# A change to a kernel

A Trainium2 kernel in raw Bass. Each change is traced through the code before it is run; then its result is given, and at the end why.

## The inputs

From the reference program:

~~~python
kernel_name = 'mk_adj_preln_d2_adj_r2_a82a8f'
~~~

The reference program's inputs, by name, type and shape:

~~~text
x: float32 [4096, 256]
adj: float32 [4096, 4096]
L0_gnn_ptr: int32 [33]
L0_gnn_Wq: float32 [256, 256]
L0_gnn_bq: float32 [256]
L0_gnn_Wk: float32 [256, 256]
L0_gnn_bk: float32 [256]
L0_gnn_Wv: float32 [256, 256]
L0_gnn_bv: float32 [256]
L1_gnn_W: float32 [256, 256]
~~~

## The kernel

This version passes the check below. Parts that the changes do not touch are left out, as marked.

~~~python
import math
import concourse.bass as bass
from concourse import mybir
from contextlib import ExitStack
from dataclasses import dataclass
F32 = mybir.dt.float32
BF16 = mybir.dt.bfloat16
F32R = mybir.dt.float32r
I32 = mybir.dt.int32
ALU = mybir.AluOpType
ACT = mybir.ActivationFunctionType
AX = mybir.AxisListType
P = 128
LN_EPS = 1e-5
FAR = -1.0e6
EPS = 1e-10
CLIP = 1.0 - 1e-7
FURTHEST = math.atanh(1.0 - 2.0 ** -23)
TINY_ARG = 0.25
PUSHED_OUT = 1.0e30
UPPER_BANK = (5, 0)
FINISH_FUNCTIONS = [(ACT.Sqrt, "squares", "roots"), (ACT.Ln, 5, 5), (ACT.Tanh, 1, 3)]
FINISH_CHUNKS = (1, 2, 4)
FIRST_BATCH = 24
@dataclass
class Step:
    n: object
    m: object
    par: int
    mp: int
    def plus(self, d):
        over = (self.par + d) // 2
        return Step(self.n + d, self.m + over, (self.par + d) % 2, (self.mp + over) % 2)
    def tile(self, half):
        return self.m + half * self.par
def step_at(n):
    return Step(n, n // 2, n % 2, (n // 2) % 2)
def graph_layers_kernel(nc, x, adj, ptr, Wq, bq, Wk, bk, Wv, bv, W, out):
    N, D = x.shape
    T = N // P
    HT = T // 2
    KD = D // P
    CH = 512
    BPC = CH // P
    NG = N // CH
    HALF = N // 2
    HC = HALF // CH
    NPTR = ptr.shape[0]
    QD = 4
    RB = P // QD
    QC = N // QD
    NQ = 4
    CC = QC // NQ
    KB = CC // RB
    PAIRS = HT // 2
    BATCH_END = (PAIRS // 2, PAIRS)
    XW = D + 2
    HALFWAY = HT // 2
# ... lines 59 to 64 stand in the diff
    adj_t = adj.rearrange("(t p) n -> t p n", p=P)
    adj_q = adj.rearrange("(t s r) (a f) -> t a r s f", s=QD, r=RB, a=QD)
    out_g = out.rearrange("(g j p) d -> g p j d", p=P, j=BPC)
    ctx = ExitStack()
    with ctx:
        def sb(name, shape, dt=F32):
            return ctx.enter_context(nc.sbuf_tensor(name, shape, dt))
        def sem(name):
            return ctx.enter_context(nc.semaphore(name))
        x1_dram = nc.dram_tensor("x1_scratch", [N, XW], F32, kind="Internal").ap()
        x1_pairs = x1_dram.rearrange("(i j p) d -> i p j d", j=2, p=P)[:, :, :, 0:D]
        x1_halves = x1_dram.rearrange("(h s p) d -> s p h d", p=P, h=2)
        x1_norms = x1_dram.rearrange("(a m u c) d -> a m c u d", a=QD, m=PAIRS, u=QD)
        w1 = sb("w1", [P, KD, D])
        bqk = sb("bqk", [P, 2, KD])
        junk = sb("junk", [P, 4, D], BF16)
        ident = sb("ident", [P, P])
        ident_b = sb("ident_b", [P, P], BF16)
        ones_b = sb("ones_b", [P, P], BF16)
        graph_col = sb("graph_col", [P, T])
        row_no = sb("row_no", [P, T])
        row_no_i = sb("row_no_i", [P, T], I32)
        ptr_i = sb("ptr_i", [P, NPTR], I32)
        ptr_f = sb("ptr_f", [P, NPTR])
        in_upper = sb("in_upper", [P, NPTR])
        below_end = sb("below_end", [P, NPTR])
        borders = sb("borders", [P, HT])
        border_hit = sb("border_hit", [P, HT])
        checks = sb("checks", [P, 4])
        fast = sb("fast", [P, 1], I32)
        ln_eps = sb("ln_eps", [P, 1])
        ones = sb("ones", [P, 1])
        bnst = sb("bnst", [P, BPC, 6])
        mv = sb("mv", [P, BPC, 2])
        rstd = sb("rstd", [P, BPC])
        mx = sb("mx", [P, 8])
        top = sb("top", [P, 1])
        least = sb("least", [P, 1])
        neg_top = sb("neg_top", [P, 2, 2])
        esum = sb("esum", [P, 2, 2, 2])
        tot = sb("tot", [P, 2])
        bn1 = sb("bn1", [P, 2, 6])
        mv1 = sb("mv1", [P, 2, 2])
        point_sq = sb("point_sq", [P, 3, T])
        sq2 = sb("sq2", [P, 8])
        mean_sq = sb("mean_sq", [P, 3, T])
        roots = sb("roots", [P, 3, T])
        alpha = sb("alpha", [P, T])
# ... lines 113 to 177 left out
        adjT_hi = [place(f"adjT_hi{i}", [P, KB, P], "scores", i * KB * P * 4, F32R) for i in range(4)]
        adjT_lo = [place(f"adjT_lo{i}", [P, KB, P], "graph", i * KB * P * 4, F32R) for i in range(2)]
        adjT_lo += [place(f"adjT_lo{2 + i}", [P, KB, P], "values", HT * XW * 4 + i * KB * P * 4, F32R) for i in range(2)]
# ... lines 181 to 189 left out
        BATCH_COLS = [(slice(None), slice(None), slice(first, end)) for first, end in
                      zip((0,) + BATCH_END, BATCH_END)]
# ... lines 192 to 208 left out
        turned = [bank12[:, :], turned_1[:, :], bank34[:, :], turned_3[:, :]]
# ... lines 210 to 215 left out
        s_ident = sem("ident_ready")
# ... lines 217 to 237 left out
        s_beside = sem("adj_upper_rest_in")
        s_adjL = [sem("adj_lower_in0"), sem("adj_lower_in1")]
        s_xt = [sem("x_pair_in0"), sem("x_pair_in1")]
        s_x1_out = sem("x1_stored")
        s_q = sem("queries_staged")
        s_qk = sem("scores_in_psum")
        s_qk_used = sem("scores_read")
        s_seen = sem("waits_carried_for_reduces")
        s_sync_seen = sem("waits_carried_for_addresses")
        s_maxU = sem("upper_maximum_ready")
        s_maxL = sem("lower_maximum_ready")
        s_expB = sem("upper_rest_exp_done")
        s_expU = sem("upper_exp_done")
        s_own = sem("own_exp_done")
        s_own_m = sem("own_exp_masked")
        s_expL = sem("lower_exp_done")
        s_pT_ps = sem("exp_turned")
        s_pT = sem("turned_exp_copied")
        s_pv = sem("group_of_values_summed")
        s_x1 = sem("x1_ready")
        s_cent = sem("centred_ready")
        s_csq = sem("centred_squared")
        s_x1_last = [sem("x1_stored_before_last"), sem("x1_stored_last")]
        s_norms = [sem("norms_back0"), sem("norms_back1")]
        s_beside_norms = sem("norms_of_last_step_copied")
        s_same = sem("same_graph_ready")
        s_pushed = sem("far_part_ready_and_block_pushed_out")
        s_early = sem("early_points_ready")
        s_cT_ps = sem("centred_turned")
        s_cT = sem("centred_copied")
        s_mx_ps = sem("product_in_psum")
        s_mx = sem("product_copied")
        g_adj = sem("general_adj_in")
        g_qk = sem("general_scores_in_psum")
        g_qk_used = sem("general_scores_read")
        g_max = sem("general_maximum_ready")
        g_exp = sem("general_exp_done")
        g_mask = sem("general_exp_masked")
        g_moved = sem("general_products_moved")
        s_f = sem("factor_step")
        s_fa = sem("factor_function")
        s_msq = sem("squares_of_pair_kept")
        s_scale = sem("scales_of_batch_ready")
        s_edge = sem("last_columns_ready")
        s_hi = sem("points_high_ready")
        s_lo = sem("points_low_ready")
        d_adj = [sem("mean_adj_in0"), sem("mean_adj_in1")]
        d_adj_1 = sem("mean_adj_second_tile_in")
        d_adj_3 = sem("mean_adj_fourth_tile_in")
# ... lines 287 to 292 stand in the diff
        d_sq = sem("mean_squares_ready")
        d_v0 = sem("finish_scale_ready")
        d_scaled = sem("mean_scaled")
        s_x1_all = sem("x1_back")
        s_out_first = sem("first_out_groups_ready")
        s_out = sem("last_out_groups_ready")
        s_stored = sem("out_stored")
        def wait(eng, s, value):
            if not isinstance(value, int) or value > 0:
                eng.wait_ge(s, value)
        def always(eng):
            eng.wait_ge(s_ident, 3)
        def steps(eng, step):
            for n in range(4):
                step(step_at(n))
            with eng.Fori(1, HT // 4 - 2) as i:
                for j in range(4):
                    step(Step(4 * i + j, 2 * i + j // 2, j % 2, j // 2))
            for n in range(HT - 8, HT):
                step(step_at(n))
        def mean_tiles(eng, step):
            with eng.Fori(2, T // 2 - 2) as i:
                for par in range(2):
                    step(2 * i + par, par)
            for t in range(T - 4, T):
                step(t, t % 2)
        def is_step(s, value):
            n = s.n if isinstance(s, Step) else s
            return isinstance(n, int) and n == value
        def after(s, value):
            n = s.n if isinstance(s, Step) else s
# ... lines 324 to 329 stand in the diff
            return 16 * (s.n // 2 + 1) if isinstance(s.n, int) else s.n * 8 - 8 * s.par + 16
        block = ctx.enter_context(nc.Block())
        @block.sync
        def _(sp):
            sp.dma_start(ptr_i[:, :], ptr.rearrange("(a k) -> a k", a=1).partition_broadcast(P)).then_inc(s_ptr, 16)
            sp.dma_start(xin[:, 0], x_g[0]).then_inc(s_xin[0], 16)
            for n, w in enumerate((Wq, Wk, Wv)):
                sp.dma_start(w_raw[:, n], w.rearrange("(h p) d -> p h d", p=P)).then_inc(s_w, 16)
            with nc.allow_non_contiguous_dma(reason="biases, one column each"):
                sp.dma_start(bqk[:, 0], bq.rearrange("(h p) -> p h", p=P)).then_inc(s_small, 16)
                sp.dma_start(bqk[:, 1], bk.rearrange("(h p) -> p h", p=P)).then_inc(s_small, 16)
            for j in range(2):
                sp.dma_start(bv_row[:, j], bv.rearrange("(a d) -> a d", a=1).partition_broadcast(P)).then_inc(s_small, 16)
            sp.dma_start(w1[:, :, :], W.rearrange("(k p) d -> p k d", p=P)).then_inc(s_small, 16)
            sp.dma_start(xin[:, 1], x_g[1]).then_inc(s_xin[1], 16)
            def x_group(g, par):
                sp.wait_ge(s_hT_ps, g - 1)
                sp.dma_start(xin[:, par], x_g[g]).then_inc(s_xin[par], 16)
            with sp.Fori(0, (NG - 2) // 2) as i:
                x_group(2 * i + 2, 0)
                x_group(2 * i + 3, 1)
            def x_pair(s):
                wait(sp, s_x1, 2 * s.n - 2)
                sp.dma_start(xt[:, s.par], x_halves[s.tile(HALFWAY)]).then_inc(s_xt[s.par], 16)
            def x1_store(s):
                sp.wait_ge(s_csq, s.n + 1)
                sp.dma_start(x1_halves[s.tile(HALFWAY)], x1[:, :, :]).then_inc(s_x1_out, 16)
            def norms_back(m, stored):
                sp.wait_ge(s_x1_out, 16 * stored)
                for a in range(QD):
                    norms_of(m, a, s_norms[1] if isinstance(m, int) and m >= BATCH_END[0] else s_norms[0])
            def norms_of(m, a, back):
                with nc.allow_non_contiguous_dma(reason="two words of each point"):
                    sp.dma_start(norms_slots[a * RB:(a + 1) * RB, :, m, :], x1_norms[a, m, :, :, D:D + 2])\
                      .then_inc(back, 16)
            def mean_adj(t, to, arrived):
                for a in (0, 2, 1, 3):
                    sp.dma_start(to[a * RB:(a + 1) * RB], adj_q[t, a]).then_inc(arrived, 16)
            sp.wait_ge(s_fast, 1)
            flag = sp.value_load(fast[0:1, 0:1], min_val=0, max_val=1)
            with sp.If(flag > 0):
                sp.dma_start(adjU[:, HALF:N], adj_t[HT][:, HALF:N]).then_inc(s_window, 16)
                sp.dma_start(adjU[:, 0:HALF], adj_t[HT][:, 0:HALF]).then_inc(s_beside, 16)
                sp.dma_start(adjL[:, 0], adj_t[0]).then_inc(s_adjL[0], 16)
                sp.wait_ge(s_v_ps, 2 * NG)
                def step(s):
                    nxt = s.plus(1)
                    if is_step(s, HT - 1):
# ... lines 378 to 397 left out
                norms_back(PAIRS - 2, HT - 2)
# ... lines 399 to 401 left out
                for a in range(0, QD, 2):
                    norms_of(PAIRS - 1, a, s_norms[1])
# ... lines 404 to 406 left out
            with sp.Else():
# ... lines 408 to 415 left out
                for m in range(PAIRS):
# ... lines 417 to 434 left out
                x1_back(i + 1)
            for g in range(NG):
                if g * BPC < FIRST_BATCH:
                    sp.wait_ge(s_out_first, g + 1)
                else:
                    sp.wait_ge(s_out, g + 1 - FIRST_BATCH // BPC)
                sp.dma_start(out_g[g], res[:, g * BPC:(g + 1) * BPC, 0:D]).then_inc(s_stored, 16)
            sp.wait_ge(s_stored, 16 * NG)
        @block.gpsimd
        def _(pool):
            pool.iota(row_no_i[:, :], pattern=[[P, T]], base=0, channel_multiplier=1).then_inc(s_rows, 1)
            pool.memset(ident[:, :], 0.0).then_inc(s_ident, 1)
            pool.memset(ones_b[:, :], 1.0).then_inc(s_ident, 1)
            pool.wait_ge(s_ident, 2)
            pool.affine_select(out=ident[:, :], in_=ident[:, :], compare_op=ALU.not_equal, fill=1.0, base=0,
                               pattern=[[-1, P]], channel_multiplier=1).then_inc(s_ident, 1)
            pool.memset(rec[:, :], 1.0)
            pool.memset(turn[:, :], 0.0)
            pool.drain()
            pool.tensor_copy(X_hi[:, :, D + 1], rec[:, :])
            pool.tensor_copy(X_lo[:, :, D + 1], turn[:, :])
            pool.wait_ge(s_kq, 2 * KD * NG // 2 + KD)
            pool.wait_ge(s_fast, 1)
            flag = pool.value_load(fast[0:1, 0:1], min_val=0, max_val=1)
            def stage(t):
                always(pool)
                pool.tensor_copy(q_hi[:, :, :].rearrange("p k c -> p (k c)"), qx[:, t, 0:D])
                pool.drain()
                pool.tensor_tensor(q_lo[:, :, :].rearrange("p k c -> p (k c)"), qx[:, t, 0:D],
                                   q_hi[:, :, :].rearrange("p k c -> p (k c)").bitcast(F32), ALU.subtract)\
                    .then_inc(s_q, 1)
            def stage_low(t):
                always(pool)
                pool.tensor_copy(q_low[:, :, :].rearrange("p k c -> p (k c)"), qx[:, t, 0:D]).then_inc(s_q, 1)
            def points_whole(pieces):
                pool.wait_ge(s_scale, 1)
                for m, u in pieces:
                    t = u * PAIRS + m
                    always(pool)
                    pool.tensor_scalar(product[:, t, 0:D], product[:, t, 0:D], 0.0, v[8][:, t:t + 1], ALU.add, ALU.mult)
                    pool.drain()
                    pool.tensor_copy(X_hi[:, t, 0:D], product[:, t, 0:D])
                    pool.drain()
                    pool.tensor_tensor(X_lo[:, t, 0:D], product[:, t, 0:D], X_hi[:, t, 0:D].bitcast(F32),
                                       ALU.subtract).then_inc(s_early, 1)
            def points_high(m):
                pool.wait_ge(s_scale, 2)
                for u in range(QD):
# ... lines 483 to 493 stand in the diff
                    last = pool.tensor_tensor(res[:, t, 0:D], res[:, t, 0:D], x1_all[:, t, :], ALU.add)
                    if t % BPC == BPC - 1:
                        last.then_inc(s_out_first, 1)
            with pool.If(flag > 0):
                def stage_pair(s):
                    wait(pool, s_qk, (HC + 1) * s.n)
                    stage(s.tile(HALFWAY) + HT)
                    stage_low(s.tile(HALFWAY))
                def mask_lower(s):
                    low = s.tile(HALFWAY)
                    pool.wait_ge(s_adjL[s.par], turns(s))
                    always(pool)
                    pool.tensor_scalar(same[:, s.par, :], graph_t[:, low, :], graph_col[:, bass.ds(low, 1)], None,
                                       ALU.is_equal).then_inc(s_same, 1)
                    pool.drain()
                    pool.tensor_scalar(factor[:, :], same[:, s.par, :], 1.0 - FAR, FAR, ALU.mult, ALU.add)
                    pool.drain()
                    wait(pool, s_maxL, s.n)
                    always(pool)
                    pool.tensor_tensor(far_part[:, :], adjL_t[:, s.par, low, :], factor[:, :], ALU.mult)
                    pool.drain()
                    pool.tensor_copy(adjL_t[:, s.par, low, :], pushed[:, :]).then_inc(s_pushed, 1)
                def step(s):
                    if not is_step(s, HT - 1):
                        stage_pair(s.plus(1))
                    if is_step(s, HT - 2):
                        points_whole(EARLY_PIECES[:BEFORE_LAST])
                    pool.wait_ge(s_own, s.n + 1)
                    always(pool)
                    pool.tensor_tensor(own[:, s.par, :], own[:, s.par, :], same[:, s.par, :], ALU.mult)\
                        .then_inc(s_own_m, 1)
                    if not is_step(s, HT - 1):
                        pool.drain()
                        mask_lower(s.plus(1))
                    if is_step(s, HT - 2):
                        points_whole(EARLY_PIECES[BEFORE_LAST:])
                stage_pair(step_at(0))
                pool.wait_ge(s_grow, NG)
                mask_lower(step_at(0))
                pool.wait_ge(s_kq, 2 * KD * NG)
                steps(pool, step)
                mean_part()
            with pool.Else():
                def pair(s):
                    for slot in range(2):
                        wait(pool, g_qk, NG * (2 * s.n + slot))
                        stage(s.tile(HALFWAY) + HT * slot)
                        stage_low(s.tile(HALFWAY) + HT * slot)
# ... lines 542 to 545 left out
        def _(pe):
# ... lines 547 to 586 left out
                                         (every, w, k, slice(h * P, (h + 1) * P)), (every, par, k, every),
                                         k == 0, k == KD - 1)
                        last.then_inc(s_kq_ps, 1)
                if g < NG - 1:
                    turn_h(g + 1, 1 - par)
                for b in range(2):
                    if b == 1:
                        graph_numbers(g)
                    wait(pe, s_v, 2 * g + b - 1)
                    for j in range(2):
                        for k in range(KD):
                            last = three(bank[6 + b][:, j * D:(j + 1) * D], hT_parts, wT_parts,
                                         (every, par, k, slice((2 * b + j) * P, (2 * b + j + 1) * P)),
                                         (every, 2, k, every), k == 0, k == KD - 1)
                    last.then_inc(s_v_ps, 1)
            turn_h(0, 0)
            pe.wait_ge(s_wt, 3)
            for g in range(NG - 1):
                project(g, g % 2)
            pe.wait_ge(s_fast, 1)
            flag = pe.value_load(fast[0:1, 0:1], min_val=0, max_val=1)
            project(NG - 1, (NG - 1) % 2)
            pe.wait_ge(s_grow, NG)
            pe.wait_ge(s_kq, 4 * NG)
            pe.wait_ge(s_key_lo, KD * NG // 2)
            pe.wait_ge(s_small, 16 * 5)
            q_parts, keysU_parts = (q_hi, q_lo), (keysU_hi, keysU_lo)
            def turn_cent(s, taken, b=7):
                pe.wait_ge(s_cent, 2 * s.n + 2)
                wait(pe, s_cT, s.n)
                wait(pe, s_mx, taken)
                for slot in range(2):
                    for k in range(KD):
                        last = pe.transpose(bank[b][:, (slot * KD + k) * P:(slot * KD + k + 1) * P],
                                            cent[:, slot, k * P:(k + 1) * P], ident[:, :])
                last.then_inc(s_cT_ps, 1)
            def product(s, turned_so_far, b=7):
                pe.wait_ge(s_cT, turned_so_far)
                for j in range(2):
                    u = 2 * s.par + j
                    for k in range(KD):
                        last = pe.matmul(bank[b][:, j * D:(j + 1) * D],
                                         centT[:, s.mp, k, u].rearrange("p a c -> p (a c)"), w1[:, k, :],
                                         start=(k == 0), stop=(k == KD - 1))
                last.then_inc(s_mx_ps, 1)
            def mean_chunk(t, par, q, n):
                if q == 0 and after(t, 3):
                    wait(pe, d_nom, t - 1)
# ... lines 635 to 641 stand in the diff
                    last = three(into[:, 0:XW], (adjT_hi[n_slot(n, q)], adjT_lo[n_slot(n, q)]), (X_hi, X_lo),
                                 (every, j, every), (every, slot, every), q == 0 and j == 0,
                                 q == NQ - 1 and j == KB - 1)
                last.then_inc(d_mm, 1)
            def first_chunk(n):
                t, q = FIRST_CHUNKS[n]
                mean_chunk(t, t % 2, q, n)
            def mean_part():
                pe.wait_ge(s_x1, T)
                first_chunk(1)
                pe.wait_ge(s_mx, HT)
                for n in range(2, FIRST):
                    first_chunk(n)
                def mean_tile(t, par):
                    for q in range(NQ):
                        mean_chunk(t, par, q, NQ * t + q)
                mean_tiles(pe, mean_tile)
            with pe.If(flag > 0):
                def scores_of(s):
                    pe.wait_ge(s_q, 2 * s.n + 2)
                    for c in range(HC + 1):
                        b = 1 + (s.par * (HC + 1) + c) % 2
                        wait(pe, s_qk_used, (HC + 1) * s.n + c - 1)
                        for k in range(KD):
                            if c < HC:
                                last = three(bank[b][:, :], q_parts, keysU_parts, (every, k, every),
                                             (every, k, slice(c * CH, (c + 1) * CH)), k == 0, k == KD - 1)
                            else:
                                last = pe.matmul(bank[b][:, 0:P], q_low[:, k, :],
                                                 keysL[:, s.tile(HALFWAY), k * P:(k + 1) * P], start=(k == 0),
                                                 stop=(k == KD - 1))
                        last.then_inc(s_qk, 1)
                def turn(s, c):
                    b = (s.par * (HC + 1) + c) % 2
                    if c == 0:
                        pe.wait_ge(s_expU, s.n + 1)
                    if c == HC:
                        pe.wait_ge(s_own_m, s.n + 1)
                    wait(pe, s_pT, (HC + 1) * s.n + c - 1)
                    if c < HC:
                        for j in range(BPC):
                            last = pe.transpose(bank[3 + b][:, j * P:(j + 1) * P],
                                                scores[:, s.par, (c * BPC + j) * P:(c * BPC + j + 1) * P], ident[:, :])
                    else:
                        last = pe.transpose(bank[3 + b][:, 0:P], own[:, s.par, :], ident[:, :])
                    last.then_inc(s_pT_ps, 1)
                def weigh(s, c):
                    b = (s.par * (HC + 1) + c) % 2
# ... lines 690 to 769 left out
        def _(act):
# ... lines 771 to 817 left out
            def cent_squares(s):
                act.wait_ge(s_cent, 2 * s.n + 2)
                always(act)
# ... lines 821 to 824 left out
            def product_out(s, b=7, to=product_slots):
# ... lines 826 to 828 left out
                always(act)
# ... lines 830 to 839 left out
            def point_roots(batch):
                c = BATCH_COLS[batch]
                act.wait_ge(s_msq, (2 * BATCH_END[batch]))
# ... lines 843 to 855 left out
            def adj_high(n, q=0):
                act.wait_ge(d_turned, n + 1)
                wait(act, d_mm, n - 3)
                act.copy(adjT_hi[n_slot(n, q)][:, :, :].rearrange("p k c -> p (k c)"), turned[n_slot(n, q)])\
                   .then_inc(d_hi, 1)
            act.wait_ge(s_fast, 1)
            flag = act.value_load(fast[0:1, 0:1], min_val=0, max_val=1)
            def mean_part():
# ... lines 864 to 869 left out
                def mean_out(t, par):
                    act.wait_ge(d_mm, place_of(t, NQ - 1) + 1)
                    bank_of_t = first_mean_bank[t] if isinstance(t, int) and t < 4 else mean_bank[par]
# ... lines 873 to 891 left out
                for n in range(6, FIRST):
# ... lines 893 to 897 left out
                def mean_tile(t, par):
                    if is_step(t, T - 4):
                        act.drain().then_inc(d_sq, 1)
                    for q in range(NQ):
                        n = NQ * (t - T + 4) + q if after(t, T - 5) and isinstance(t, int) else -1
                        if n in FINISH_CHUNKS:
                            function(*FINISH_FUNCTIONS[FINISH_CHUNKS.index(n)], mean_sq, slice(0, FIRST_BATCH))
# ... lines 905 to 921 left out
            with act.If(flag > 0):
# ... lines 923 to 936 left out
                def step(s):
# ... lines 938 to 959 left out
                    for n, function_of in enumerate((point_roots, point_logs, point_tanh)):
                        if is_step(s, HT - 6 + n):
                            if n == 0:
                                act.wait_ge(s_norms[0], 16 * QD * BATCH_END[0])
# ... lines 964 to 990 left out
                act.wait_ge(s_norms[1], 16 * (QD * (PAIRS - BATCH_END[0]) - QD // 2))
                act.wait_ge(s_beside_norms, 1)
                mean_part()
            with act.Else():
# ... lines 995 to 1014 left out
                act.wait_ge(s_norms[0], 16 * QD * BATCH_END[0])
# ... lines 1016 to 1020 left out
                act.wait_ge(s_norms[1], 16 * QD * (PAIRS - BATCH_END[0]))
                mean_part()
        @block.vector
        def _(dve):
# ... lines 1025 to 1032 left out
            def normalise(g, par):
# ... lines 1034 to 1036 left out
                for j in range(BPC):
                    last = dve.tensor_scalar(xin[:, par, j, :], xin[:, par, j, :], mv[:, j, 0:1], rstd[:, j:j + 1],
                                             ALU.subtract, ALU.mult)
                last.then_inc(s_norm, 1)
            def low_h(g, par):
                for k in range(KD):
                    dve.wait_ge(s_hT_hi, KD * g + k + 1)
                    dve.scalar_tensor_tensor(out=hT_lo[:, par, k, :], in0=bank[k][:, :], scalar=0.0,
                                             in1=hT_hi[:, par, k, :].bitcast(F32), op0=ALU.max,
                                             op1=ALU.subtract).then_inc(s_hT, 1)
# ... lines 1047 to 1058 left out
            for n in range(3):
                dve.wait_ge(s_wt_hi, n + 1)
                dve.tensor_tensor(wT_lo[:, n].rearrange("p k d -> p (k d)"), bank[2 + n][:, :],
                                  wT_hi[:, n].rearrange("p k d -> p (k d)").bitcast(F32), ALU.subtract)\
# ... lines 1063 to 1086 left out
            dve.tensor_tensor(checks[:, 2:3], checks[:, 0:1], checks[:, 1:2], ALU.subtract)
# ... lines 1088 to 1096 left out
            def project(g, par):
# ... lines 1098 to 1102 left out
                if gu >= 0:
                    for h in range(KD):
                        dve.wait_ge(s_kq, 4 * g + KD + h + 1)
                        dve.scalar_tensor_tensor(out=keysU_lo[:, h, gu * CH:(gu + 1) * CH], in0=bank[2 + KD + h][:, :],
                                                 scalar=bqk[:, 1, h:h + 1],
                                                 in1=keysU_hi[:, h, gu * CH:(gu + 1) * CH].bitcast(F32),
                                                 op0=ALU.add, op1=ALU.subtract).then_inc(s_key_lo, 1)
# ... lines 1110 to 1125 left out
            def centre(s):
# ... lines 1127 to 1136 left out
                for slot in range(2):
                    dve.tensor_scalar(cent[:, slot], x1[:, slot, 0:D], mv1[:, slot, 0:1], 0.0, ALU.subtract, ALU.max)\
# ... lines 1139 to 1175 left out
            def points_norms(batch):
# ... lines 1177 to 1182 left out
                tt(both, most, v0.unsqueeze(1).to_broadcast([P, 2, QD, BATCH_END[batch] - c[2].start]), ALU.mult)
# ... lines 1184 to 1211 left out
            def points_argument(batch):
# ... lines 1213 to 1215 left out
                tt(v2, v2, v5, ALU.subtract)
                dve.drain()
                dve.scalar_tensor_tensor(out=v2, in0=v2, scalar=0.5, in1=v6, op0=ALU.mult, op1=ALU.mult)
                dve.drain()
                tt(v3, v2, v7, ALU.add).then_inc(s_f, 1)
            def points_factor(batch):
                c = BATCH_COLS[batch]
                v0, v3, v4, v5, v6, v8 = (Vh[i][c] for i in (0, 3, 4, 5, 6, 8))
                both = pair_sq[:, :, :, c[2]]
                dve.drain()
                tt(v4, v4, both[:, 1], ALU.mult)
                dve.drain()
                tt(v5, v4, v4, ALU.mult)
                dve.drain()
                dve.scalar_tensor_tensor(out=v5, in0=v5, scalar=-0.5, in1=msq_slots[c], op0=ALU.mult, op1=ALU.mult)
                dve.drain()
                function_done()
                tt(v6, v3, v3, ALU.mult)
                tt(v0, v3, v4, ALU.mult)
                dve.drain()
                tt(v6, v6, v5, ALU.mult)
                dve.drain()
                ts(v6, v6, 0.5, None, ALU.add)
                dve.drain()
                dve.reciprocal(v6, v6)
                dve.drain()
                dve.scalar_tensor_tensor(out=v8, in0=v6, scalar=1e-15, in1=v0, op0=ALU.max, op1=ALU.mult).then_inc(s_scale, 1)
            def points_edge(batch):
                c = BATCH_COLS[batch]
                v6, v7 = (Vh[i][c] for i in (6, 7))
                dve.drain()
                ts(v7, v6, 1e-15, -1.0, ALU.max, ALU.add)
                dve.drain()
                dve.tensor_copy(quarters(X_hi[:, :, D])[c], v7)
                dve.drain()
                tt(quarters(X_lo[:, :, D])[c], v7, quarters(X_hi[:, :, D])[c].bitcast(F32), ALU.subtract)\
                    .then_inc(s_edge, 1)
            def points_low(m):
                for u in range(QD):
                    t = u * PAIRS + m
                    dve.wait_ge(s_hi, (m - BATCH_END[0]) * QD + u + 1)
                    dve.scalar_tensor_tensor(out=X_lo[:, t, 0:D], in0=product[:, t, 0:D], scalar=v[8][:, t:t + 1],
                                             in1=X_hi[:, t, 0:D].bitcast(F32), op0=ALU.mult,
                                             op1=ALU.subtract).then_inc(s_lo, 1)
            def adj_turn(t, par, q, n):
                early = isinstance(t, int) and t < 4
                if q == 0 and early:
                    dve.wait_ge((d_adj[0], d_adj_1, d_adj[1], d_adj_3)[t], 16 * QD)
# ... lines 1264 to 1269 stand in the diff
            def adj_low(n, q=0):
                hi = adjT_hi[n_slot(n, q)][:, :, :].rearrange("p k c -> p (k c)").bitcast(F32)
                dve.wait_ge(d_hi, n + 1)
                dve.tensor_tensor(adjT_lo[n_slot(n, q)][:, :, :].rearrange("p k c -> p (k c)"), turned[n_slot(n, q)],
                                  hi, ALU.subtract).then_inc(d_lo, 1)
            def first_turn(n):
                t, q = FIRST_CHUNKS[n]
                adj_turn(t, t % 2, q, n)
            dve.wait_ge(s_grow, NG)
            flag = dve.value_load(fast[0:1, 0:1], min_val=0, max_val=1)
            def mean_part():
                def finish_root(c):
                    ts(mean_sq[:, 0, c], mean_sq[:, 1, c], -1.0, 1.0, ALU.mult, ALU.add)
                    dve.drain()
                    ts(mean_sq[:, 0, c], mean_sq[:, 0, c], EPS, None, ALU.max).then_inc(s_f, 1)
                def finish_mean(c):
                    function_done()
                    ts(V[0][:, c], roots[:, 0, c], 1.0, None, ALU.add)
                    dve.drain()
                    dve.reciprocal(V[0][:, c], V[0][:, c])
                    dve.drain()
                    tt(V[1][:, c], V[0][:, c], roots[:, 1, c], ALU.mult)
                    dve.drain()
                    ts(V[2][:, c], V[1][:, c], EPS, CLIP, ALU.max, ALU.min)
                    ts(V[1][:, c], V[1][:, c], EPS, None, ALU.max)
                    dve.drain()
                    artanh_start(V[2][:, c], V[5][:, c], V[6][:, c])
                def finish_series(c):
                    dve.drain()
                    artanh_series(V[2][:, c], V[6][:, c], V[7][:, c])
                    dve.reciprocal(V[1][:, c], V[1][:, c])
                    dve.drain()
                    tt(V[0][:, c], V[0][:, c], V[1][:, c], ALU.mult)
                def finish_scaled(c):
                    artanh_end(V[2][:, c], V[5][:, c], V[6][:, c], V[7][:, c])
                    tt(V[2][:, c], V[2][:, c], alpha[:, c], ALU.mult)
                    dve.drain()
                    dve.scalar_tensor_tensor(out=V[0][:, c], in0=V[2][:, c], scalar=FURTHEST, in1=V[0][:, c], op0=ALU.min,
                                             op1=ALU.mult)
                    dve.drain()
                    tt(V[1][:, c], V[0][:, c], roots[:, 2, c], ALU.mult)
                    dve.drain()
                    ts(V[1][:, c], V[1][:, c], EPS, None, ALU.max).then_inc(s_f, 1)
                def finish_exp(c):
                    dve.drain()
                    dve.reciprocal(V[2][:, c], V[1][:, c])
                    dve.drain()
                    tt(V[0][:, c], V[0][:, c], V[2][:, c], ALU.mult)
                    dve.drain()
                    function_done()
                    tt(V[0][:, c], V[0][:, c], V[3][:, c], ALU.mult)
                FINISH_PARTS = (finish_root, finish_mean, finish_series, finish_scaled, finish_exp)
                def add_layer(t):
                    last = dve.scalar_tensor_tensor(out=res[:, t, 0:D], in0=res[:, t, 0:D], scalar=v[0][:, t:t + 1],
                                                    in1=x1_all[:, t, :], op0=ALU.mult, op1=ALU.add)
                    if t % BPC == BPC - 1:
                        last.then_inc(s_out, 1)
                def mean_scales(t, tiles, ready):
                    cols = bass.ds(t, tiles)
                    dve.wait_ge(d_nom, ready)
                    ts(sgn[:, 0:tiles], res[:, cols, D:D + 2], 0.0, 2.0, ALU.is_ge, ALU.mult)
                    dve.drain()
                    ts(sgn[:, 0:tiles], sgn[:, 0:tiles], -1.0, None, ALU.add)
                    dve.drain()
                    tt(size[:, 0:tiles], res[:, cols, D:D + 2], sgn[:, 0:tiles], ALU.mult)
                    dve.drain()
                    ts(rec[:, cols], size[:, 0:tiles, 0], EPS, None, ALU.max)
                    tt(turn[:, cols], sgn[:, 0:tiles, 0], sgn[:, 0:tiles, 1], ALU.mult)
                    dve.tensor_copy(alpha[:, cols], size[:, 0:tiles, 1])
                    dve.drain()
                    dve.reciprocal(rec[:, cols], rec[:, cols])
                    dve.drain()
                    tt(turn[:, cols], turn[:, cols], rec[:, cols], ALU.mult).then_inc(d_r, tiles)
                def mean_tile(t, par):
                    if is_step(t, T - 4):
                        dve.wait_ge(d_sq, 1)
                    for q in range(NQ):
                        if q < NQ - 1:
                            adj_turn(t, par, q + 1, NQ * t + q + 1)
                        elif not is_step(t, T - 1):
                            adj_turn(t + 1, 1 - par, 0, NQ * t + NQ)
                        adj_low(NQ * t + q, q)
                        n = NQ * (t - T + 4) + q if after(t, T - 5) and isinstance(t, int) else -1
                        if 0 <= n < len(FINISH_PARTS):
                            FINISH_PARTS[n](slice(0, FIRST_BATCH))
                        if n == len(FINISH_PARTS) - 1:
                            dve.drain().then_inc(d_v0, 1)
                        if q == 0 and par == 1:
                            mean_scales(t - 3, 2, t - 1)
                first_turn(3)
                adj_low(2)
                first_turn(4)
# ... lines 1362 to 1390 stand in the diff
                mean_scales(T - 2, 1, T - 1)
                mean_scales(T - 1, 1, T)
                dve.wait_ge(s_x1_all, 16 * HT)
                dve.wait_ge(d_sq, 2)
                for part in FINISH_PARTS:
                    part(slice(FIRST_BATCH, T))
                dve.drain()
                for t in range(FIRST_BATCH, T):
                    add_layer(t)
            with dve.If(flag > 0):
                def scores_upper(s, between=None):
                    dve.wait_ge(s_window, 16 * s.n + 16)
                    wait(dve, s_pT_ps, (HC + 1) * (s.n - 2) + HC)
                    for c in range(HC):
                        if c == 2 and between is not None:
                            between()
                        dve.wait_ge(s_qk, (HC + 1) * s.n + c + 1)
                        dve.sem_inc(s_seen, 1)
                        dve.tensor_tensor_reduce(out=scores[:, s.par, c * CH:(c + 1) * CH],
                                                 in0=adjU[:, HALF + c * CH:HALF + (c + 1) * CH],
                                                 in1=bank[1 + (s.par * (HC + 1) + c) % 2][:, :], scale=1.0,
                                                 scalar=-3.0e38, op0=ALU.add, op1=ALU.max,
                                                 accum_out=mx[:, c:c + 1]).then_inc(s_qk_used, 1)
                def scores_lower(s):
                    dve.drain()
                    dve.wait_ge(s_same, s.n + 1)
                    dve.wait_ge(s_qk, (HC + 1) * s.n + HC + 1)
                    dve.tensor_tensor(near_part[:, :], same[:, s.par, :], bank[1 + (s.par * (HC + 1) + HC) % 2][:, 0:P],
                                      ALU.mult).then_inc(s_qk_used, 1)
                def maximum(par, slot, done):
                    dve.drain()
                    dve.scalar_tensor_tensor(out=top[:, :], in0=least[:, :], scalar=FAR, in1=top[:, :],
                                             op0=ALU.mult, op1=ALU.max)
                    dve.drain()
                    dve.tensor_scalar(neg_top[:, par, slot:slot + 1], top[:, :], -2.0, None, ALU.mult).then_inc(done, 1)
                def maximum_upper(s):
                    dve.wait_ge(s_beside, 16 * s.n + 16)
                    dve.tensor_reduce(least[:, :], adjU[:, 0:HALF], AX.X, ALU.min)
                    dve.tensor_reduce(top[:, :], mx[:, 0:HC], AX.X, ALU.max)
                    maximum(s.par, 1, s_maxU)
                def maximum_lower(s):
                    dve.wait_ge(s_adjL[s.par], turns(s))
                    dve.wait_ge(s_pushed, s.n + 1)
                    dve.drain()
                    wait(dve, s_pT_ps, (HC + 1) * (s.n - 1))
                    dve.sem_inc(s_seen, 1)
                    dve.tensor_tensor_reduce(out=own[:, s.par, :], in0=far_part[:, :], in1=near_part[:, :], scale=1.0,
                                             scalar=-3.0e38, op0=ALU.add, op1=ALU.max, accum_out=top[:, :])
# ... lines 1439 to 1468 left out
                def norms_beside():
                    dve.wait_ge(s_csq, HT)
                    for slot in range(2):
                        a = 2 * slot + 1
                        for u in range(QD):
                            last = dve.tensor_copy(norms_slots[a * RB:(a + 1) * RB, u, PAIRS - 1, :],
# ... lines 1475 to 1483 left out
                adj_low(0)
# ... lines 1485 to 1487 left out
                adj_low(1)
                norms_beside()
                mean_part()
            with dve.Else():
# ... lines 1492 to 1532 left out
                adj_low(0)
                first_turn(2)
                adj_low(1)
# ... lines 1536 to 1554 left out
~~~

## The check

Each version is built for the chip and then run in the instruction-level simulator with its race detector on. The run must end, and the outputs must be finite and agree with the reference within bounds. A version can fail by a data race, a semaphore race, a deadlock, NaN or inf, wrong values, a read of memory that it has not written, or a refusal by the build. The simulator fills memory that was never written with NaN and refuses most reads of bytes that still belong to an earlier tile. The race detector takes semaphore waits and drains, with what follows from them, as order. Queue order serves between TensorE's matmuls and transposes, except in the row-tile case below; on another engine it does not order a compute instruction's write after an earlier compute instruction's read, whatever the distance. It also counts as data races, when nothing orders them, two engines on one PSUM bank and 32-partition quadrant, reads included; two matmuls from different row tiles of one tiling mode into one bank and quadrant; and two Pool instructions in which different Q7 cores both read or both write the same 16 partitions, the cores being counted from each operand's start partition. A wait on an engine's compute instruction covers its earlier compute instructions. Most reads of SBUF or PSUM bytes last written under another tensor's name are refused, padding included.

## Change 1, to the kernel above

~~~diff
--- before.py
+++ after.py
@@ -59,6 +59,7 @@
     FIRST_CHUNKS = ([(t, q) for t in range(4) for q in range(2)] + [(t, q) for q in range(2, NQ) for t in range(2)]
                     + [(t, q) for t in range(2, 4) for q in range(2, NQ)])
     FIRST = len(FIRST_CHUNKS)
+    POOL_LOW = tuple(range(3, FIRST, 2))
     HALF_SCALE = 0.5 / float(D) ** 0.5
     x_g = x.rearrange("(g j p) d -> g p j d", p=P, j=BPC)
     x_halves = x.rearrange("(h s p) d -> s p h d", p=P, h=2)
@@ -287,6 +288,7 @@
         d_turned = sem("adj_chunk_turned")
         d_hi = sem("turned_adj_high_ready")
         d_lo = sem("turned_adj_low_ready")
+        d_lo_beside = sem("turned_adj_low_by_gpsimd_ready")
         d_mm = sem("chunk_of_mean_summed")
         d_nom = sem("mean_copied")
         d_r = sem("mean_scales_ready")
@@ -324,6 +326,8 @@
             return not isinstance(n, int) or n > value
         def place_of(t, q):
             return FIRST_CHUNKS.index((t, q)) if isinstance(t, int) and t < 4 else NQ * t + q
+        def low_count(n):
+            return n + 1 - (sum(k < n for k in POOL_LOW) if isinstance(n, int) else len(POOL_LOW))
         def n_slot(n, q):
             return n % 4 if isinstance(n, int) else q
         def turns(s):
@@ -483,11 +487,25 @@
                     t = u * PAIRS + m
                     pool.tensor_scalar(X_hi[:, t, 0:D], product[:, t, 0:D], 0.0, v[8][:, t:t + 1], ALU.add,
                                        ALU.mult).then_inc(s_hi, 1)
+            def adj_low_beside(n):
+                slot = n % 4
+                pool.wait_ge(d_hi, n + 1)
+                always(pool)
+                pool.tensor_tensor(adjT_lo[slot][:, :, :].rearrange("p k c -> p (k c)"), turned[slot],
+                                   adjT_hi[slot][:, :, :].rearrange("p k c -> p (k c)").bitcast(F32), ALU.subtract)\
+                    .then_inc(d_lo_beside, 1)
             EARLY_PIECES = [(m, u) for m in range(BATCH_END[0]) for u in range(QD)]
             BEFORE_LAST = 6
             def mean_part():
-                for m in range(BATCH_END[0], PAIRS):
-                    points_high(m)
+                for n in POOL_LOW[:3]:
+                    adj_low_beside(n)
+                points_high(4)
+                points_high(5)
+                adj_low_beside(POOL_LOW[3])
+                points_high(6)
+                points_high(7)
+                for n in POOL_LOW[4:]:
+                    adj_low_beside(n)
                 pool.wait_ge(s_x1_all, 16 * HT)
                 for t in range(FIRST_BATCH):
                     pool.wait_ge(d_scaled, t + 1)
@@ -635,7 +653,10 @@
                 if is_step(t, 0):
                     pe.wait_ge(s_early if q < 2 else s_lo, KB * (q % 2 + 1))
                     pe.wait_ge(s_edge, q // 2 + 1)
-                pe.wait_ge(d_lo, n + 1)
+                if isinstance(n, int) and n in POOL_LOW:
+                    pe.wait_ge(d_lo_beside, POOL_LOW.index(n) + 1)
+                else:
+                    pe.wait_ge(d_lo, low_count(n))
                 into = first_mean_bank[t] if isinstance(t, int) and t < 4 else mean_bank[par]
                 for j in range(KB):
                     slot = (j % QD) * PAIRS + 2 * q + j // QD
@@ -1264,6 +1285,8 @@
                 elif q == 0:
                     dve.wait_ge(d_adj[par], 16 * QD * (t // 2) if isinstance(t, int) else 8 * QD * t - 8 * QD * par)
                 source = first_adj[t] if early else adjL_q[:, par]
+                if isinstance(n, int) and n - 4 in POOL_LOW:
+                    dve.wait_ge(d_lo_beside, POOL_LOW.index(n - 4) + 1)
                 dve.transpose(turned[n_slot(n, q)].rearrange("p (b s r) -> p s b r", s=QD, r=RB),
                               source[:, :, q * CC:(q + 1) * CC].rearrange("p s (b c) -> p s b c", c=RB))\
                    .then_inc(d_turned, 1)
@@ -1362,29 +1385,26 @@
                 dve.drain()
                 first_turn(5)
                 points_norms(1)
-                adj_low(3)
                 points_series(1)
                 adj_low(4)
                 points_ratio(1)
                 points_argument(1)
-                adj_low(5)
                 first_turn(6)
                 points_factor(1)
                 adj_low(6)
                 points_edge(1)
                 first_turn(7)
                 points_low(4)
-                adj_low(7)
                 points_low(5)
                 first_turn(8)
                 adj_low(8)
                 first_turn(9)
                 points_low(6)
-                adj_low(9)
                 points_low(7)
                 for n in range(10, FIRST):
                     first_turn(n)
-                    adj_low(n)
+                    if n not in POOL_LOW:
+                        adj_low(n)
                 adj_turn(4, 0, 0, FIRST)
                 mean_scales(0, 2, 2)
                 mean_tiles(dve, mean_tile)
~~~

### Trace

1. Hunks in order.
- `POOL_LOW = tuple(range(3, FIRST, 2))`: the chunk numbers given to GpSimd.
- New semaphore `d_lo_beside`.
- `low_count(n)`: the `d_lo` value for chunk n, less the GpSimd chunks.
- `adj_low_beside(n)` on GpSimd reads `turned[n % 4]` and `adjT_hi[n % 4]`, writes `adjT_lo[n % 4]`, increments `d_lo_beside`. GpSimd's `mean_part` interleaves it with `points_high(4..7)`.
- TensorE's `mean_chunk` picks `d_lo_beside` or `d_lo`.
- VectorE's `adj_turn` gains a `d_lo_beside` wait, for integer n only.
- VectorE's `mean_part` loses `adj_low` of 3, 5, 7, 9 and the later odd n.

2. Sizes. `points_high(4)` to `points_high(7)` must cover `range(BATCH_END[0], PAIRS)`, so PAIRS = 8, HT = 16, T = 32, N = 4096. Then QC = 1024, CC = 256, RB = 32, KB = 8. FIRST_CHUNKS has 8 + 4 + 4 = 16 entries: 0..7 are (0,0),(0,1),(1,0),(1,1),(2,0),(2,1),(3,0),(3,1); 8..11 are (0,2),(1,2),(0,3),(1,3); 12..15 are (2,2),(2,3),(3,2),(3,3). POOL_LOW = 3, 5, 7, 9, 11, 13, 15.

3. Is the new GpSimd operand legal? The Trainium skill's PSUM page says GpSimd cannot touch PSUM. `turned = [bank12[:, :], turned_1[:, :], bank34[:, :], turned_3[:, :]]`, and odd n uses only slots 1 and 3. The definitions of `turned_1` and `turned_3` are left out. The names separate them from the bank tensors, and choosing only odd n fits SBUF, but this remains unseen. `adjT_hi` and `adjT_lo` are placed in SBUF regions. Both inputs are fp32 views and the output is F32R, as in the existing `q_lo` subtraction on GpSimd.

4. Do the counts agree? VectorE now increments `d_lo` for 0, 1, 2, 4, 6, 8, 10, 12, 14, then for 16 onward. `low_count(4)` = 5 − 1 = 4, matching 0, 1, 2, 4. `low_count(14)` = 15 − 6 = 9, matching. `low_count(16)` = 17 − 7 = 10, matching nine early ones plus chunk 16. For a loop-valued n it gives n + 1 − 7, the same formula. `d_lo_beside` reaches 1..7 in POOL_LOW order. Counts close.

5. Can the new order lock? GpSimd does 3, 5, 7, then `points_high(4)`. Chunk 7 needs `first_turn(7)`, which VectorE issues before `points_low(4)`, and that turn waits only for GpSimd's chunk 3. ScalarE's `adj_high(7)` waits `d_mm` 4, so chunk 3 on TensorE, which needs `d_lo_beside` 1. GpSimd's chunk 9 follows `points_high(5)`; VectorE reaches `first_turn(9)` after `points_low(5)` and waits `d_lo_beside` 2, chunk 5. `points_low(6)` comes after turn 9, and `points_high(6)` after GpSimd's chunk 9. Chunk 8 of the product needs `s_lo` 8, which `points_low(4)` and `(5)` supply. No cycle shows.

6. Is `adjT_lo` overwritten early? GpSimd's chunk 7 rewrites slot 3 after `d_hi` 8; `adj_high(7)` had waited `d_mm` 4, so TensorE has finished with chunk 3. Chunk 13 on slot 1 is behind `d_mm` 10, hence chunk 9. The line `wait(act, d_mm, n - 3)` closes this.
For the later VectorE writes, `adj_low(17)` waits `d_hi` 18, hence `d_mm` 14, so chunk 13 has been used and GpSimd's write of it is complete.

7. Is `turned` overwritten early by VectorE within the first chunks? Turn 7 waits `d_lo_beside` 1 (chunk 3), turn 9 waits 2, turn 11 waits 3, turn 13 waits 4, turn 15 waits 5 (chunk 11). Those close. The even slots remain on VectorE: turn 12 after `adj_low(8)` is covered because `adj_low(10)` waits `d_hi` 11, which followed `d_turned` 11, an increment of a VectorE instruction issued after `adj_low(8)`. Closed by "a wait covers its earlier ones".

8. Who waits for GpSimd's chunks 13 and 15 before their slots are turned again? These would be turns 17 and 19. After the `range(10, FIRST)` loop, VectorE runs `adj_turn(4, 0, 0, FIRST)`: n = 16, n − 4 = 12, not in POOL_LOW, slot 0. Then `mean_scales(0, 2, 2)`, then `mean_tiles(dve, mean_tile)`.
`mean_tiles` begins with `eng.Fori(2, T // 2 - 2) as i` and `step(2 * i + par, par)`. The first trip has t = 4 as a loop value, not a Python integer. `mean_tile` calls `adj_turn(t, par, q + 1, NQ * t + q + 1)`: n stands for 17 but is an expression. The guard `isinstance(n, int) and n - 4 in POOL_LOW` is false, so no wait is emitted. `n_slot(n, 1)` returns 1. The transpose for 17 writes `turned[1]`, which GpSimd's `adj_low_beside(13)` reads (13 % 4 = 1).

9. Does something else order them? VectorE's last waits before turn 17 are:
- `first_turn(15)`: `d_lo_beside` 5, chunk 11.
- `adj_low(14)`: `d_hi` 15; `adj_high(14)` waited `d_mm` 11, TensorE through chunk 10.
- `adj_turn` 16: `d_adj[0]`, set by adjacency loads. The issuing lines on SP are left out, and they cannot name the new semaphore.
- `mean_scales(0, 2, 2)`: `d_nom` 2. `mean_out(1)` waits `place_of(1, 3) + 1` = 12, TensorE through chunk 11, hence GpSimd's chunk 11.
Some ScalarE lines are left out, but `adj_high(16)` itself awaits only `d_mm` 13, chunk 12, whose low part is VectorE's, and VectorE awaits its `d_hi` 17 in `adj_low(16)`, only after turn 17. GpSimd's chunk 13 enters a consumer's order first at `d_mm` 14, the sum of chunk 13, and none of VectorE's waits before turn 17 follows that.
The drains in `mean_scales` hold only VectorE. Formerly `adj_low(13)` was a VectorE instruction, so those drains covered it; now the reader is on another engine.

10. Turn 19 against GpSimd's chunk 15: before it, `adj_low(17)` gives `d_mm` 14, chunk 13. Chunk 15 needs `d_mm` 16. The same gap appears on slot 3. Turns 21 and later are behind these chunks by the ordinary `d_mm` chain: `adj_low(19)` gives `d_mm` 16.

11. Verdict. The GpSimd read of `turned_1` for chunk 13 and the VectorE write of it for chunk 17 have no wait between them, since the guard drops the wait exactly where n becomes a loop value. Chunk 15 against 19 is the second case. The absent order does not depend on timing, so a race detector meets it on every schedule. If the overwrite landed early, wrong values could also follow, but the race comes first. The remaining doubt is the left-out placement of `turned_1` and `turned_3`, and the left-out SP waits behind `d_adj[0]`. The forecast is a data race.

Verdict before the run: it fails with a data race (chance of passing: 8 in 100).

### Result

The version failed with a data race.

~~~text
RaceCondition: Single-core race (core 0)
WRITE(turned_1_96) without proper synchronization with prior op READ(turned_1_96) which is Pool instruction #211, but this WRITE is only synchronized with Pool instructions through #210.
Prior Instruction I-1209 :  PL TensorTensor wait:S[ident_ready]>=3 out=[dt.float32r@adjT_lo1_93_set:[[1024, 128], [1, 1024]]] in=[dt.float32@turned_1_96_set:[[1024, 128], [1, 1024]], dt.float32@adjT_hi1_89_set:[[1024, 128], [1, 1024]]] op=AluOpType.subtract  update:S[turned_adj_low_by_gpsimd_ready]++1
Current Instruction I-13964 : DVE StreamTranspose out=[dt.float32@turned_1_96_set:[[1024, 128], [32, 4], [128, 8], [1, 32]]] in=[dt.float32@adjL_79_set+256:[[8192, 128], [1024, 4], [1, 256]]]  update:S[adj_chunk_turned]++1
~~~

## Trying a fix

Steps 8 to 10 found it. The READ of `turned_1_96` by Pool #211, I-1209, is `adj_low_beside(13)`; the WRITE by DVE I-13964 is the turn for chunk 17. Slot 3, chunks 15 and 19, needs the same cure: one wait for all `len(POOL_LOW)` increments before the loop.

~~~diff
--- before.py
+++ after.py
@@ -1407,4 +1407,5 @@
                         adj_low(n)
                 adj_turn(4, 0, 0, FIRST)
+                dve.wait_ge(d_lo_beside, len(POOL_LOW))
                 mean_scales(0, 2, 2)
                 mean_tiles(dve, mean_tile)
~~~

Count 7 puts GpSimd's reads for chunks 13 and 15 before turns 17 and 19, and no later chunk uses GpSimd. The wait should not lock: chunk 15 needs `d_hi` 16, which the old `adj_low(15)` awaited before `mean_scales` too, and turn 15 is already issued. Even slots stay ordered by `d_hi` and the drains. The remaining risk is a later fault the first one hid, in the loop or the general branch. Chance of passing: 88 in 100.

The patched version passed the check.

The run confirms that one wait before the loop closes the reported race and shows no second fault; the patched version was not run on a chip. It cures the fault and keeps all seven GpSimd chunks. It also orders more than the fault needs: `mean_scales(0, 2, 2)` and turns 17 and 18 now wait for chunk 15, though turn 17 needs only count 6. That pair 15 and 19 raced was never tested alone.

## Why change 1 failed

The rule that decides, from the message and the Trainium skill's architecture page, is that engines are ordered only by semaphores. In the kernel before the change `adj_low(13)` and `adj_low(15)` ran on VectorE, and the drains in `mean_scales` ordered their reads before the loop's turns. On a chip the transpose could overwrite the data while GpSimd still reads it; not run.

The trace in hindsight. Steps 8 and 9 decided it, and they hold. The counts recount: `low_count(14)` 9, `low_count(16)` 10, `d_lo_beside` 5 for chunk 11, `d_mm` 14 for chunk 13. Step 3 rested on the left-out `turned_1` and `turned_3`; the build accepted the operand, and the message shows `turned_1` as a tensor of its own. Step 9's doubt about unseen SP waits is settled, since none of them ordered the pair. Step 10's pair 15 and 19 is named by no message; the patched version orders it with the same wait.

To carry over. When a buffer's reader moves to another engine, check that every later writer of its slots is ordered after that reader, by a wait of its own or by what follows from other waits. Include the first loop trips after the unrolled part, where an `isinstance(n, int)` guard silently emits nothing.
